# Split-product term order on the tensor engine, the feed-forward operand waits, and the schedule of the late attention steps

A Trainium2 kernel in raw Bass, reviewed for correctness before it was run.

## The reference

~~~python
import numpy as np
import jax
import jax.numpy as jnp
def _softmax(x, axis=-1):
    return jax.nn.softmax(x, axis=axis)
def _gelu(x):
    return jax.nn.gelu(x, approximate=True)
def _silu(x):
    return jax.nn.silu(x)
def _sigmoid(x):
    return jax.nn.sigmoid(x)
def _layernorm(x, axis=-1, eps=1e-05):
    m = jnp.mean(x, axis=axis, keepdims=True)
    v = jnp.var(x, axis=axis, keepdims=True)
    return (x - m) / jnp.sqrt(v + eps)
def _scatter_add(tgt, idx, src, axis=0):
    return tgt.at[idx].add(src)
def _segment_sum(src, seg, n):
    return jax.ops.segment_sum(src, seg, n)
kernel_name = 'mk_sandwich_d1_jaxref_r4_a2945f'
def setup_inputs(seed: int=0):
    np.random.seed(seed)
    _w = jnp.asarray
    def _L0_attn_setup():
        import jax, jax.numpy as jnp
        import numpy as np
        CHUNK = 64
        NORM_EPS = 1e-05
        DENOM_EPS = 1.0
        B, S, HID, H = (4, 1024, 256, 8)
        D = HID // H
        def rmsnorm(x, w, eps=NORM_EPS):
            var = jnp.mean(x * x, axis=-1, keepdims=True)
            return x * jax.lax.rsqrt(var + eps) * w
        def chunked_linear_attn(q, k, v):
            b, s, h, d = q.shape
            n = s // CHUNK
            def to_chunks(x):
                return x.reshape(b, n, CHUNK, h, d).transpose(1, 0, 3, 2, 4)
            qc, kc, vc = (to_chunks(q), to_chunks(k), to_chunks(v))
            mask = jnp.tril(jnp.ones((CHUNK, CHUNK), dtype=q.dtype))
            def step(state, inp):
                qq, kk, vv = inp
                inter = jnp.einsum('bhcd,bhde->bhce', qq, state)
                scores = jnp.einsum('bhcd,bhed->bhce', qq, kk) * mask
                intra = jnp.einsum('bhce,bhed->bhcd', scores, vv)
                state = state + jnp.einsum('bhcd,bhce->bhde', kk, vv)
                return (state, inter + intra)
            init = jnp.zeros((b, h, d, d), dtype=q.dtype)
            _, o = jax.lax.scan(step, init, (qc, kc, vc))
            return o.transpose(1, 0, 3, 2, 4).reshape(b, s, h, d)
        key = jax.random.key(seed)
        k0, k1, k2, k3, k4 = jax.random.split(key, 5)
        hidden_states = jax.random.normal(k0, (B, S, HID), dtype=jnp.float32)
        Wq = jax.random.normal(k1, (HID, HID), dtype=jnp.float32) * 0.02
        Wk = jax.random.normal(k2, (HID, HID), dtype=jnp.float32) * 0.02
        Wv = jax.random.normal(k3, (HID, HID), dtype=jnp.float32) * 0.02
        Wo = jax.random.normal(k4, (HID, HID), dtype=jnp.float32) * 0.02
        norm_w = jnp.ones((D,), dtype=jnp.float32)
        return {'hidden_states': hidden_states, 'Wq': Wq, 'Wk': Wk, 'Wv': Wv, 'Wo': Wo, 'norm_w': norm_w}
    _L0_attn_in = _L0_attn_setup()
    def _L0_ffn_setup():
        import jax, jax.numpy as jnp
        import numpy as np
        import math
        GOLDEN_CENTER = 1.0 / math.e
        GOLDEN_LOWER = 0.5 - math.log(4.0 / 3.0)
        GOLDEN_UPPER = 0.5
        B, T, D = (4, 512, 256)
        E = 8
        I = 1024 // (E // 2)
        def _routing_weights(x, Wr, temperature):
            inh = jax.nn.sigmoid(x @ Wr / temperature)
            in_zone = (inh >= GOLDEN_LOWER) & (inh <= GOLDEN_UPPER)
            dist = jnp.abs(inh - GOLDEN_CENTER)
            w = jnp.exp(-dist / 0.1) * in_zone.astype(x.dtype)
            wsum = w.sum(axis=-1, keepdims=True)
            no_expert = wsum < 1e-08
            fb = jnp.exp(-dist / 0.3)
            _, top2 = jax.lax.top_k(fb, 2)
            fb_mask = jax.nn.one_hot(top2, E, dtype=x.dtype).sum(axis=-2)
            fb_w = fb * fb_mask
            fb_w = fb_w / jnp.clip(fb_w.sum(axis=-1, keepdims=True), 1e-08)
            w = jnp.where(no_expert, fb_w, w)
            wsum = w.sum(axis=-1, keepdims=True)
            return w / jnp.clip(wsum, 1e-08)
        key = jax.random.key(seed)
        k = jax.random.split(key, 6)
        s_d = 1.0 / math.sqrt(D)
        s_i = 1.0 / math.sqrt(I)
        return {'x': jax.random.normal(k[0], (B, T, D), jnp.float32), 'Wg': jax.random.normal(k[1], (E, D, I), jnp.float32) * s_d, 'Wu': jax.random.normal(k[2], (E, D, I), jnp.float32) * s_d, 'Wd': jax.random.normal(k[3], (E, I, D), jnp.float32) * s_i, 'Wr': jax.random.normal(k[4], (D, E), jnp.float32) * s_d, 'temperature': jnp.ones((1,), jnp.float32)}
    _L0_ffn_in = _L0_ffn_setup()
    _d = {'L0_attn_hidden_states': _L0_attn_in['hidden_states'], 'L0_attn_Wq': _L0_attn_in['Wq'], 'L0_attn_Wk': _L0_attn_in['Wk'], 'L0_attn_Wv': _L0_attn_in['Wv'], 'L0_attn_Wo': _L0_attn_in['Wo'], 'L0_attn_norm_w': _L0_attn_in['norm_w'], 'L0_ffn_Wg': _L0_ffn_in['Wg'], 'L0_ffn_Wu': _L0_ffn_in['Wu'], 'L0_ffn_Wd': _L0_ffn_in['Wd'], 'L0_ffn_Wr': _L0_ffn_in['Wr'], 'L0_ffn_temperature': _L0_ffn_in['temperature']}
    _x0 = _d['L0_attn_hidden_states']
    _d['L0_attn_hidden_states'] = jax.random.normal(jax.random.fold_in(jax.random.key(seed), 1), (2, 4096, 256), dtype=_x0.dtype)
    del _x0
    return _d
def reference(L0_attn_hidden_states, L0_attn_Wq, L0_attn_Wk, L0_attn_Wv, L0_attn_Wo, L0_attn_norm_w, L0_ffn_Wg, L0_ffn_Wu, L0_ffn_Wd, L0_ffn_Wr, L0_ffn_temperature):
    def _L0_attn_ref(hidden_states, Wq, Wk, Wv, Wo, norm_w):
        import jax, jax.numpy as jnp
        import numpy as np
        CHUNK = 64
        NORM_EPS = 1e-05
        DENOM_EPS = 1.0
        B, S, HID, H = (4, 1024, 256, 8)
        D = HID // H
        def rmsnorm(x, w, eps=NORM_EPS):
            var = jnp.mean(x * x, axis=-1, keepdims=True)
            return x * jax.lax.rsqrt(var + eps) * w
        def chunked_linear_attn(q, k, v):
            b, s, h, d = q.shape
            n = s // CHUNK
            def to_chunks(x):
                return x.reshape(b, n, CHUNK, h, d).transpose(1, 0, 3, 2, 4)
            qc, kc, vc = (to_chunks(q), to_chunks(k), to_chunks(v))
            mask = jnp.tril(jnp.ones((CHUNK, CHUNK), dtype=q.dtype))
            def step(state, inp):
                qq, kk, vv = inp
                inter = jnp.einsum('bhcd,bhde->bhce', qq, state)
                scores = jnp.einsum('bhcd,bhed->bhce', qq, kk) * mask
                intra = jnp.einsum('bhce,bhed->bhcd', scores, vv)
                state = state + jnp.einsum('bhcd,bhce->bhde', kk, vv)
                return (state, inter + intra)
            init = jnp.zeros((b, h, d, d), dtype=q.dtype)
            _, o = jax.lax.scan(step, init, (qc, kc, vc))
            return o.transpose(1, 0, 3, 2, 4).reshape(b, s, h, d)
        b, s, _ = hidden_states.shape
        q = jnp.einsum('bsd,ed->bse', hidden_states, Wq).reshape(b, s, H, D)
        k = jnp.einsum('bsd,ed->bse', hidden_states, Wk).reshape(b, s, H, D)
        v = jnp.einsum('bsd,ed->bse', hidden_states, Wv).reshape(b, s, H, D)
        o = chunked_linear_attn(q, k, v)
        z = jnp.cumsum(k, axis=1)
        denom = jnp.maximum(jnp.abs(jnp.sum(q * z, axis=-1)), DENOM_EPS)[..., None]
        o = o / denom
        o = rmsnorm(o, norm_w)
        o = o.reshape(b, s, H * D)
        return jnp.einsum('bse,de->bsd', o, Wo)
    def _L0_ffn_ref(x, Wg, Wu, Wd, Wr, temperature):
        import jax, jax.numpy as jnp
        import numpy as np
        import math
        GOLDEN_CENTER = 1.0 / math.e
        GOLDEN_LOWER = 0.5 - math.log(4.0 / 3.0)
        GOLDEN_UPPER = 0.5
        B, T, D = (4, 512, 256)
        E = 8
        I = 1024 // (E // 2)
        def _routing_weights(x, Wr, temperature):
            inh = jax.nn.sigmoid(x @ Wr / temperature)
            in_zone = (inh >= GOLDEN_LOWER) & (inh <= GOLDEN_UPPER)
            dist = jnp.abs(inh - GOLDEN_CENTER)
            w = jnp.exp(-dist / 0.1) * in_zone.astype(x.dtype)
            wsum = w.sum(axis=-1, keepdims=True)
            no_expert = wsum < 1e-08
            fb = jnp.exp(-dist / 0.3)
            _, top2 = jax.lax.top_k(fb, 2)
            fb_mask = jax.nn.one_hot(top2, E, dtype=x.dtype).sum(axis=-2)
            fb_w = fb * fb_mask
            fb_w = fb_w / jnp.clip(fb_w.sum(axis=-1, keepdims=True), 1e-08)
            w = jnp.where(no_expert, fb_w, w)
            wsum = w.sum(axis=-1, keepdims=True)
            return w / jnp.clip(wsum, 1e-08)
        weights = _routing_weights(x, Wr, temperature)
        gate = jnp.einsum('btd,edi->beti', x, Wg)
        up = jnp.einsum('btd,edi->beti', x, Wu)
        h = jax.nn.silu(gate) * up
        e_out = jnp.einsum('beti,eid->betd', h, Wd)
        out = jnp.einsum('bte,betd->btd', weights, e_out)
        return out
    x = L0_attn_hidden_states
    x = x + _layernorm(_L0_attn_ref(_layernorm(x, axis=-1), L0_attn_Wq, L0_attn_Wk, L0_attn_Wv, L0_attn_Wo, L0_attn_norm_w), axis=-1)
    x = x + _layernorm(_L0_ffn_ref(_layernorm(x, axis=-1), L0_ffn_Wg, L0_ffn_Wu, L0_ffn_Wd, L0_ffn_Wr, L0_ffn_temperature), axis=-1)
    return x
_drawn_inputs = setup_inputs
def setup_inputs(seed=0):
    import zlib
    import numpy as np
    out = dict(_drawn_inputs(seed))
    spreads = {'L0_attn_norm_w': (1.0, 0.2)}
    factors = {}
    for name, (base, spread) in spreads.items():
        noise = np.random.default_rng([zlib.crc32(name.encode()), seed]).standard_normal(out[name].shape)
        drawn = base * np.exp(spread * noise) if base else spread * noise
        out[name] = jnp.asarray(drawn.astype(out[name].dtype))
    for name, factor in factors.items():
        out[name] = (out[name] * factor).astype(out[name].dtype)
    return out
~~~

## The kernel before

This version passed the check below.

Parts that the change does not touch are left out, as marked.

~~~python
import math
from contextlib import ExitStack
import concourse.bass as bass
from concourse import mybir
B, S, HID = 2, 4096, 256
H, D = 8, 32
E, INNER = 8, 256
P = 128
KT = HID // P
HG = H * D // P
HPG = H // HG
MT = INNER // P
CHUNK = P
ROWS = 256
BLOCKS = S // ROWS
TILES = B * ROWS // P
TOK = TILES * P
VA = D + 1
GV = HPG * VA
LN_EPS = 1e-5
RMS_EPS = 1e-5
DENOM_EPS = 1.0
CENTER = 1.0 / math.e
LOWER = 0.5 - math.log(4.0 / 3.0)
UPPER = 0.5
TINY = 1e-8
STEPS = [
    [("xt", 0), ("xt", 1)],
    [("kv", 0), ("q", 0)],
    [("q", 1)],
    [("kt", 0), ("kv", 1)],
    [("s", 0, 0)],
    [("s", 0, 1), ("kt", 1)],
    [("o", 0), ("su", 0)],
    [("s", 1, 0), ("kv", 2), ("keep_x1",)],
    [("s", 1, 1), ("norm_stats", 0)],
    [("o", 1), ("su", 1), ("kt", 2), ("norm_apply", 0)],
    [("s", 2, 0), ("ot", 0)],
    [("s", 2, 1), ("norm_stats", 1), ("kv", 3)],
    [("o", 2), ("su", 2), ("kt", 3), ("norm_apply", 1)],
    [("s", 3, 0), ("ot", 1)],
    [("s", 3, 1), ("norm_stats", 2), ("wo", 0)],
    [("o", 3), ("su", 3), ("norm_apply", 2), ("ln2_stats", 0)],
    [("norm_stats", 3), ("ot", 2), ("ln2_apply", 0)],
    [("norm_apply", 3), ("ln2_add", 0), ("ln3_stats", 0)],
    [("ot", 3), ("ln3_apply", 0)],
    [("wo", 1)],
    [("ln2_stats", 1)],
    [("ln2_apply", 1)],
    [("ft", 0), ("ln2_add", 1), ("ln3_stats", 1)],
    [],
    [("ln3_apply", 1)],
    [("ft", 1)],
    [("ft_out", 0), ("ft_out", 1)],
    [],
]
ROUTER = ("r",)
PSUM_STEPS = [s for after in STEPS for s in after if s[0] in ("xt", "q", "kv", "kt", "s", "o", "su", "ot", "wo", "ft")]
PSUM_STEPS.append(ROUTER)
NUMBER = {s: n for n, s in enumerate(PSUM_STEPS)}
N_PSUM = len(PSUM_STEPS)
def build_program(nc, x, wq_t, wkv_t, wo_t, norm_w, wg, wu, wd, wr, temperature, out):
    f32, f32r = mybir.dt.float32, mybir.dt.float32r
    ALU, ACT, AX = mybir.AluOpType, mybir.ActivationFunctionType, mybir.AxisListType
    ctx = ExitStack()
    with ctx:
        def sb(name, shape, dt=f32):
            return ctx.enter_context(nc.sbuf_tensor(name, shape, dt))
        def sem(name):
            return ctx.enter_context(nc.semaphore(name))
        w_hi = sb("w_hi", [P, 3 * E, 2, 256], f32r)
        w_lo = sb("w_lo", [P, 3 * E, 2, 256], f32r)
        wq_hi, wq_lo = sb("wq_hi", [P, KT, HID], f32r), sb("wq_lo", [P, KT, HID], f32r)
        wkv_hi, wkv_lo = sb("wkv_hi", [P, KT, 2 * HID], f32r), sb("wkv_lo", [P, KT, 2 * HID], f32r)
        wo_hi, wo_lo = sb("wo_hi", [P, HG, HID], f32r), sb("wo_lo", [P, HG, HID], f32r)
        wr_raw = sb("wr_raw", [P, KT, E])
        wr_hl = sb("wr_hl", [P, KT, 2 * E], f32r)
        wr_h0 = sb("wr_h0", [P, KT, 2 * E], f32r)
        nw = sb("nw", [P, HG])
        temp = sb("temp", [P, 1])
        half_inv_t = sb("half_inv_t", [P, 1])
        xs = sb("xs", [P, TILES, HID])
        rows = sb("rows", [P, TILES, HID])
        xt_hi, xt_lo = sb("xt_hi", [P, KT, TOK], f32r), sb("xt_lo", [P, KT, TOK], f32r)
        q_t = sb("q_t", [P, HG, TOK])
        k_sb = sb("k_sb", [P, TILES, H * D])
        v_sb = sb("v_sb", [P, TILES, H, VA])
        kz = sb("kz", [P, HG, HPG, P])
        prob = sb("prob", [P, H, P])
        fin = prob[:, :, :].rearrange("p (t a) n -> p t (a n)", t=TILES)
        state = sb("state", [P, B, HG, GV])
        state_add = sb("state_add", [P, HG, GV])
        o_sb = sb("o_sb", [P, 2, H, VA])
        o_sq = sb("o_sq", [P, H, VA])
        o_n = sb("o_n", [P, 2, H, D])
        ot_hi, ot_lo = (xt[:, 0, :].rearrange("p (a g n) -> p a g n", a=2, g=HG) for xt in (xt_hi, xt_lo))
        x1 = sb("x1", [P, TILES, HID])
        ft_hi, ft_lo = sb("ft_hi", [P, KT, TOK], f32r), sb("ft_lo", [P, KT, TOK], f32r)
        h_hi, h_lo = sb("h_hi", [P, 2, MT, TOK], f32r), sb("h_lo", [P, 2, MT, TOK], f32r)
        NSTAGE = 6
        late = sb("late", [P, NSTAGE * 512])
        h_f = late[:, 0:1024].rearrange("p (m n) -> p m n", m=MT)
        acc = late[:, 1024:2048].rearrange("p (t n) -> p t n", t=TILES)
        x1_kept = late[:, 2048:3072].rearrange("p (t n) -> p t n", t=TILES)
        bn1, bn2, bn3, bn4 = (sb(f"bn{n}", [P, TILES, 6]) for n in (1, 2, 3, 4))
        mv1, mv2, mv3, mv4 = (sb(f"mv{n}", [P, TILES, 2]) for n in (1, 2, 3, 4))
        var1, var2, var3, var4 = (sb(f"var{n}", [P, TILES]) for n in (1, 2, 3, 4))
        rstd1, rstd2, rstd3, rstd4 = (sb(f"rstd{n}", [P, TILES]) for n in (1, 2, 3, 4))
        shift1, shift2, shift3, shift4 = (sb(f"shift{n}", [P, TILES]) for n in (1, 2, 3, 4))
        den2, ssq = sb("den2", [P, H]), sb("ssq", [P, H])
        rms_in, rms_f = sb("rms_in", [P, H]), sb("rms_f", [P, 2, H])
        ident = sb("ident", [P, P])
        causal = sb("causal", [P, 1, P])
        diag = sb("diag", [P, 1, HPG, VA])
        before = sb("before", [P, 1, E, E])
        minus_half, minus_one = sb("minus_half", [P, H]), sb("minus_one", [P, TILES])
        euler = sb("euler", [P, TILES, E])
        rz = sb("rz", [P, TILES, 2, E])
        logit, tanh, inh = (sb(n, [P, TILES, E]) for n in ("logit", "tanh", "inh"))
        off, neg_off, dist, zone, zone2 = (sb(n, [P, TILES, E]) for n in ("off", "neg_off", "dist", "zone", "zone2"))
        expo, fallback, cube, rank = (sb(n, [P, TILES, E]) for n in ("expo", "fallback", "cube", "rank"))
        nearer, as_near = sb("nearer", [P, TILES, E, E]), sb("as_near", [P, TILES, E, E])
        kinds = sb("kinds", [P, 2, TILES, E])
        sums, guarded, chosen = (sb(n, [P, 2, TILES]) for n in ("sums", "guarded", "chosen"))
        route = sb("route", [P, TILES, E])
        def bank(name):
            return ctx.enter_context(nc.psum_tensor(name, [P, 512], f32))
# ... lines 128 to 136 left out
        xn_ready = counter("xn_ready", 1)
        xt_hi_ready = counter("xt_hi_ready", KT)
        xt_ready = counter("xt_ready", KT)
        q_ready = counter("q_ready", HG)
        k_ready = counter("k_ready", TILES)
# ... lines 142 to 158 left out
        x1_copied = counter("x1_copied", 1)
        ft_hi_ready = counter("ft_hi_ready", 2)
        ft_ready = counter("ft_ready", 2)
        moments_ready = [counter(f"moments{n}_ready", k) for n, k in ((1, 1), (2, 2), (3, 2), (4, 1))]
        rstd_ready = [counter(f"rstd{n}_ready", k) for n, k in ((1, 1), (2, 2), (3, 2), (4, 1))]
# ... lines 164 to 189 left out
        def reach(eng, count, block, k):
            s, per_block, first = count
            base, offset = block
            value = offset * per_block + k + first
            if isinstance(base, int):
                if base * per_block + value > first:
                    eng.wait_ge(s, base * per_block + value)
            else:
                eng.wait_ge(s, base * per_block + value)
        READ_OUT = {ROUTER: (rz_copied, 1)}
        for n in range(KT):
            READ_OUT["xt", n] = (xt_ready, n + 1)
        for n in range(HG):
            READ_OUT["q", n] = (q_ready, n + 1)
        for t in range(TILES):
            READ_OUT["kv", t] = (v_ready, t + 1)
            READ_OUT["kt", t] = (kz_ready, t + 1)
            for g in range(HG):
                READ_OUT["s", t, g] = (prob_ready, HG * t + g + 1)
            READ_OUT["o", t] = (o_copied, t + 1)
            READ_OUT["su", t] = (su_read, t + 1)
            READ_OUT["ot", t] = (ot_ready, t + 1)
        for p in range(2):
            READ_OUT["wo", p] = (wo_copied, p + 1)
            READ_OUT["ft", p] = (ft_ready, p + 1)
        def att_bank(step):
            return att_ps[NUMBER[step] % 2]
        UNITS = 3 * E
        def unit_src(u):
            return (wg, wu, wd)[u % 3][u // 3, :, :].rearrange("(k p) n -> p k n", p=P)
        def stage(u):
            n = (u + 4) % NSTAGE
            return n, late[:, 512 * n:512 * n + 512].rearrange("p (k n) -> p k n", k=2)
        wq_raw = late[:, 0:512].rearrange("p (k n) -> p k n", k=KT)
        wkv_raw = late[:, 512:1536].rearrange("p (k n) -> p k n", k=KT)
        wo_raw = late[:, 1536:2048].rearrange("p (k n) -> p k n", k=HG)
        ATT_W = 3
        def rows_of(dram, b, row):
            return dram[b, bass.ds(row, ROWS), :].rearrange("(c p) n -> p c n", p=P)
        def tiles_of(tensor, b):
            return tensor[:, b:TILES:B, :]
        block_scope = ctx.enter_context(nc.Block())
        @block_scope.sync
        def _(sp):
            def load_x(row):
                for b in range(B):
                    sp.dma_start(tiles_of(xs, b), rows_of(x, b, row)).then_inc(x_loaded[0], 16)
            def store_out(block, row):
                reach(sp, out_ready, block, 1)
                for b in range(B):
                    sp.dma_start(rows_of(out, b, row), tiles_of(x1_kept, b)).then_inc(out_stored[0], 16)
            sp.sem_inc(out_stored[0], out_stored[2])
            load_x(0)
            sp.dma_start(wq_raw, wq_t.rearrange("(k p) n -> p k n", p=P)).then_inc(att_w_loaded[0], 16)
            sp.dma_start(wkv_raw, wkv_t.rearrange("(k p) n -> p k n", p=P)).then_inc(att_w_loaded[1], 16)
            sp.dma_start(nw[:, :], norm_w).then_inc(small_loaded, 16)
            sp.dma_start(wr_raw[:, :, :], wr.rearrange("(k p) n -> p k n", p=P)).then_inc(small_loaded, 16)
            sp.dma_start(temp[:, :], temperature.partition_broadcast(P)).then_inc(small_loaded, 16)
            sp.dma_start(wo_raw, wo_t.rearrange("(k p) n -> p k n", p=P)).then_inc(att_w_loaded[2], 16)
            for u in range(UNITS):
                n, slot = stage(u)
                if u >= 2:
                    sp.wait_ge(w_ready, {2: 1, 3: 2, 4: 2, 5: 3}.get(u, ATT_W + u - NSTAGE + 1))
                sp.dma_start(slot, unit_src(u)).then_inc(stage_loaded[n], 16)
            reach(sp, x1_ready, (0, 0), 2)
            load_x(ROWS)
            with sp.Fori(1, BLOCKS - 1) as i:
                reach(sp, x1_ready, (i, 0), 2)
                load_x(i * ROWS + ROWS)
                store_out((i, -1), i * ROWS - ROWS)
            store_out((BLOCKS - 2, 0), (BLOCKS - 2) * ROWS)
            store_out((BLOCKS - 1, 0), (BLOCKS - 1) * ROWS)
            reach(sp, out_stored, (BLOCKS, 0), 0)
        @block_scope.tensor
        def _(pe):
            def products(dst, pairs, start=True, stop=True):
                terms = [t for (l_hi, l_lo), (r_hi, r_lo) in pairs
                         for t in ((l_hi, r_hi), (l_hi, r_lo), (l_lo, r_hi))]
                for n, (lhs, rhs) in enumerate(terms):
                    last = nc.tensor.matmul(dst, lhs, rhs, start=start and n == 0, stop=stop and n == len(terms) - 1)
                return last
            def att_step(step, a):
                if step not in NUMBER:
                    return
                kind, dst, number = step[0], att_bank(step), NUMBER[step]
                before_it = [m for m in range(number) if m % 2 == number % 2]
                if before_it:
                    reach(pe, READ_OUT[PSUM_STEPS[before_it[-1]]][0], a, READ_OUT[PSUM_STEPS[before_it[-1]]][1])
                else:
                    m = max(m for m in range(N_PSUM) if m % 2 == number % 2)
                    count, k = READ_OUT[PSUM_STEPS[m]]
                    reach(pe, count, (a[0], a[1] - 1), k)
                if kind == "xt":
                    k = step[1]
                    reach(pe, xn_ready, a, 1)
                    for t in range(TILES):
                        last = nc.tensor.transpose(dst[:, t * P:t * P + P], rows[:, t, k * P:k * P + P], ident[:, :])
                elif kind == "q":
                    g = step[1]
                    reach(pe, xt_ready, a, KT)
                    last = products(dst[:, :], [((wq_hi[:, k, g * P:g * P + P], wq_lo[:, k, g * P:g * P + P]),
                                                 (xt_hi[:, k, :], xt_lo[:, k, :])) for k in range(KT)])
                elif kind == "kv":
                    t = slice(step[1] * P, step[1] * P + P)
                    reach(pe, xt_ready, a, KT)
                    last = products(dst[:, :], [((xt_hi[:, k, t], xt_lo[:, k, t]), (wkv_hi[:, k, :], wkv_lo[:, k, :]))
                                                for k in range(KT)])
                elif kind == "kt":
                    t = step[1]
                    reach(pe, k_ready, a, t + 1)
                    for g in range(HG):
                        last = nc.tensor.transpose(dst[:, g * P:g * P + P], k_sb[:, t, g * P:g * P + P], ident[:, :])
                elif kind == "s":
                    t, g = step[1:]
                    reach(pe, q_ready, a, g + 1)
                    reach(pe, kz_ready, a, t + 1)
                    for j in range(HPG):
                        last = nc.tensor.matmul(dst[:, j * P:j * P + P], kz[:, g, j, :], q_t[:, g, t * P:t * P + P],
                                                start=True, stop=True)
                elif kind == "o":
                    t = step[1]
                    reach(pe, prob_ready, a, HG * t + HG)
                    reach(pe, v_ready, a, t + 1)
                    reach(pe, state_ready, a, t - B + 1)
                    for g in range(HG):
                        nc.tensor.matmul(dst[:, g * GV:g * GV + GV], q_t[:, g, t * P:t * P + P], state[:, t % B, g, :],
                                         start=True, stop=False)
                        for j in range(HPG):
                            h = g * HPG + j
                            last = nc.tensor.matmul(dst[:, h * VA:h * VA + VA], prob[:, h, :], v_sb[:, t, h, :],
                                                    start=False, stop=j == HPG - 1)
                elif kind == "su":
                    t = step[1]
                    for g in range(HG):
                        last = nc.tensor.matmul(dst[:, g * GV:g * GV + GV], k_sb[:, t, g * P:g * P + P],
                                                v_sb[:, t, g * HPG:g * HPG + HPG, :], start=True, stop=True)
                elif kind == "ot":
                    t = step[1]
                    reach(pe, on_ready, a, t + 1)
                    for g in range(HG):
                        last = nc.tensor.transpose(dst[:, g * P:g * P + P], o_n[:, t % 2, g * HPG:g * HPG + HPG, :],
                                                   ident[:, :])
                elif kind == "wo":
                    p = step[1]
                    reach(pe, ot_ready, a, 2 * p + 2)
                    for t in range(2):
                        last = products(dst[:, t * HID:t * HID + HID],
                                        [((ot_hi[:, t, g, :], ot_lo[:, t, g, :]), (wo_hi[:, g, :], wo_lo[:, g, :]))
                                         for g in range(HG)])
                elif kind == "ft":
                    p = step[1]
                    reach(pe, x1n_ready, a, p + 1)
                    for k in range(KT):
                        for t in range(2):
                            c = (2 * k + t) * P
                            last = nc.tensor.transpose(dst[:, c:c + P], rows[:, 2 * p + t, k * P:k * P + P], ident[:, :])
                elif kind == "r":
                    reach(pe, ft_ready, a, 2)
                    for t in range(TILES):
                        cols, ts = dst[:, t * 2 * E:(t + 1) * 2 * E], slice(t * P, t * P + P)
                        for k in range(KT):
                            nc.tensor.matmul(cols, ft_hi[:, k, ts], wr_hl[:, k, :], start=k == 0, stop=False)
                            last = nc.tensor.matmul(cols, ft_lo[:, k, ts], wr_h0[:, k, :], start=False, stop=k == KT - 1)
                last.then_inc(att_done[0], 1)
            def up(e, m, f):
                reach(pe, ft_ready, f, 2)
                reach(pe, h_ready, f, 2 * e + m - 1)
                c = slice(m * P, m * P + P)
                for n, dst in ((0, gate_ps[m]), (1, up_ps[m])):
                    last = products(dst[:, :], [((w_hi[:, 3 * e + n, k, c], w_lo[:, 3 * e + n, k, c]),
                                                 (ft_hi[:, k, :], ft_lo[:, k, :])) for k in range(KT)])
                last.then_inc(up_done[0], 1)
            def down(e, p, f):
                reach(pe, h_lo_ready, f, 2 * e + 2)
                reach(pe, down_read, f, 2 * e + p - 1)
                for t in range(2):
                    c = slice((2 * p + t) * P, (2 * p + t) * P + P)
                    last = products(down_ps[p][:, t * HID:t * HID + HID],
                                    [((h_hi[:, e % 2, m, c], h_lo[:, e % 2, m, c]),
                                      (w_hi[:, 3 * e + 2, m, :], w_lo[:, 3 * e + 2, m, :])) for m in range(MT)])
                last.then_inc(down_done[0], 1)
            def attention(n, a):
                for step in STEPS[n]:
                    att_step(step, a)
            def first_expert(a, f):
                attention(0, a)
                for m in range(MT):
                    up(1, m, f)
                    if m > 0:
                        attention(2 * m, a)
                    down(0, m, f)
                    attention(2 * m + 1, a)
            def rest(a, f):
                for e in range(2, E - 1):
                    for m in range(MT):
                        up(e, m, f)
                        attention(4 * e - 4 + 2 * m, a)
                        down(e - 1, m, f)
                        attention(4 * e - 3 + 2 * m, a)
                up(E - 1, 0, f)
                up(E - 1, 1, f)
                down(E - 2, 0, f)
                for n in range(4 * E - 8, 4 * E - 4):
                    attention(n, a)
                down(E - 2, 1, f)
                up(0, 0, a)
                att_step(ROUTER, a)
                down(E - 1, 0, f)
                up(0, 1, a)
                down(E - 1, 1, f)
            pe.wait_ge(const_ready, 1)
            pe.wait_ge(w_ready, ATT_W)
            for n in range(len(STEPS)):
                attention(n, (0, 0))
            pe.wait_ge(wr_ready, 1)
            att_step(ROUTER, (0, 0))
            pe.wait_ge(w_ready, ATT_W + UNITS)
            up(0, 0, (0, 0))
            up(0, 1, (0, 0))
            first_expert((1, 0), (0, 0))
            with pe.Fori(1, BLOCKS - 1) as i:
                rest((i, 0), (i, -1))
                first_expert((i, 1), (i, 0))
            rest((BLOCKS - 1, 0), (BLOCKS - 2, 0))
            f = (BLOCKS - 1, 0)
            for e in range(1, E):
                for m in range(MT):
                    up(e, m, f)
                    down(e - 1, m, f)
            down(E - 1, 0, f)
            down(E - 1, 1, f)
        @block_scope.scalar
        def _(act):
            def copy(dst, src):
                return nc.scalar.activation(dst, src, ACT.Copy)
            def ln_apply(n, k, a, dst, src, tiles, shift, rstd):
                reach(act, rstd_ready[n - 1], a, k)
                for t in tiles:
                    last = nc.scalar.activation(dst[:, t, :], src[:, t, :], ACT.Identity, bias=shift[:, t:t + 1],
                                                scale=rstd[:, t:t + 1])
                return last
            def normalise_x(a):
                ln_apply(1, 1, a, rows, xs, range(TILES), shift1, rstd1).then_inc(xn_ready[0], 1)
            def normalise_out(f):
                ln_apply(4, 1, f, fin, fin, range(TILES), shift4, rstd4).then_inc(fin_ready[0], 1)
            def att_step(step, a):
                kind = step[0]
                if step in NUMBER and kind not in ("s", "su", "ft"):
                    reach(act, att_done, a, NUMBER[step] + 1)
                    src = att_bank(step)
# ... lines 440 to 453 left out
                elif kind == "o":
# ... lines 455 to 460 left out
                    nc.scalar.activation(o_sq[:, :, :], o_sb[:, t % 2, :, :], ACT.Square).then_inc(o_squared[0], 1)
                elif kind == "ot":
                    t = step[1]
                    copy(ot_hi[:, t % 2, :, :], src[:, 0:HG * P].rearrange("p (g n) -> p g n", g=HG))\
# ... lines 465 to 469 left out
                elif kind == "ft_out":
                    p = step[1]
                    reach(act, att_done, a, NUMBER["ft", p] + 1)
                    reach(act, up_done, a, 0)
                    copy(ft_hi[:, :, p * 2 * P:(p + 1) * 2 * P], att_bank(("ft", p))[:, :].rearrange("p (k n) -> p k n", k=KT))\
                        .then_inc(ft_hi_ready[0], 1)
                elif kind == "ln2_apply":
                    p = step[1]
                    ln_apply(2, p + 1, a, rows, rows, range(2 * p, 2 * p + 2), shift2, rstd2).then_inc(ln2_applied[0], 1)
                elif kind == "ln3_apply":
                    p = step[1]
                    ln_apply(3, p + 1, a, rows, x1, range(2 * p, 2 * p + 2), shift3, rstd3).then_inc(x1n_ready[0], 1)
# ... lines 482 to 498 left out
            def high(e, m, f):
                reach(act, h_ready, f, 2 * e + m + 1)
                reach(act, down_done, f, 2 * e - 2)
                copy(h_hi[:, e % 2, m, :], h_f[:, m, :]).then_inc(h_hi_ready[0], 1)
            def attention(n, a, f=None):
                for step in STEPS[n]:
                    if step[0] == "keep_x1":
                        if f is not None:
                            keep_x1(f)
                    else:
# ... lines 509 to 523 left out
            def first_expert(a, f, done):
                if a is not None:
                    attention(0, a, f)
                silu(1, 0, f)
                high(1, 0, f)
                if a is not None:
                    attention(1, a, f)
                if done is not None:
                    normalise_out(done)
                if a is not None:
                    attention(2, a, f)
                silu(1, 1, f)
                high(1, 1, f)
                if a is not None:
                    attention(3, a, f)
            def rest(a, f, more=True):
                for e in range(2, E - 1):
                    for m in range(MT):
# ... lines 542 to 561 left out
            normalise_x((0, 0))
            for n in range(len(STEPS)):
                attention(n, (0, 0))
                if n < UNITS:
# ... lines 566 to 574 left out
            high(0, 1, (0, 0))
            first_expert((1, 0), (0, 0), None)
            with act.Fori(1, BLOCKS - 1) as i:
                rest((i, 0), (i, -1))
                first_expert((i, 1), (i, 0), (i, -1))
            rest((BLOCKS - 1, 0), (BLOCKS - 2, 0), more=False)
            f = (BLOCKS - 1, 0)
            first_expert(None, f, (BLOCKS - 2, 0))
            keep_x1(f)
            for e in range(2, E):
# ... lines 585 to 589 left out
        def _(dve):
            def settle(ins):
                ins.then_inc(dve_own, 1)
                dve.wait_ge(dve_own, 1).then_inc(dve_own, -1)
            def low(dst, src, high_part):
                return nc.vector.tensor_tensor(dst, src, high_part.bitcast(f32), ALU.subtract)
            def ln_stats(n, src, tiles, bn, mv):
                for t in tiles:
# ... lines 598 to 605 left out
            def att_step(step, a):
# ... lines 607 to 634 left out
                elif kind == "norm_apply":
                    t = step[1]
                    reach(dve, rms_ready, a, t + 1)
                    if t >= 2:
                        reach(dve, att_done, a, NUMBER["ot", t - 2] + 1)
                    nc.vector.tensor_tensor(o_n[:, t % 2, :, :], o_sb[:, t % 2, :, 0:D],
                                            rms_f[:, t % 2, :].unsqueeze(2).broadcast_to([P, H, D]), ALU.mult)\
                        .then_inc(on_ready[0], 1)
                elif kind == "ot":
                    t = step[1]
                    reach(dve, ot_hi_ready, a, t + 1)
                    low(ot_lo[:, t % 2, :, :], att_bank(step)[:, 0:HG * P].rearrange("p (g n) -> p g n", g=HG),
                        ot_hi[:, t % 2, :, :]).then_inc(ot_ready[0], 1)
                elif kind == "ln2_stats":
                    p = step[1]
                    reach(dve, wo_copied, a, p + 1)
                    ln_stats(2, rows, range(2 * p, 2 * p + 2), bn2, mv2)
                elif kind == "ln2_add":
                    p = step[1]
                    ts = slice(2 * p, 2 * p + 2)
                    reach(dve, ln2_applied, a, p + 1)
                    reach(dve, x1_copied, a, 0)
                    nc.vector.tensor_tensor(x1[:, ts, :], rows[:, ts, :], xs[:, ts, :], ALU.add).then_inc(x1_ready[0], 1)
                elif kind == "ln3_stats":
                    p = step[1]
                    reach(dve, x1_ready, a, p + 1)
                    ln_stats(3, x1, range(2 * p, 2 * p + 2), bn3, mv3)
                elif kind == "ft_out":
                    p = step[1]
                    c = slice(p * 2 * P, (p + 1) * 2 * P)
                    reach(dve, ft_hi_ready, a, p + 1)
                    low(ft_lo[:, :, c], att_bank(("ft", p))[:, :].rearrange("p (k n) -> p k n", k=KT), ft_hi[:, :, c])\
                        .then_inc(ft_ready[0], 1)
            def hidden(e, m, f):
                reach(dve, silu_ready, f, 2 * e + m + 1)
# ... lines 670 to 673 left out
            def add_down(e, p, f):
# ... lines 675 to 677 left out
                for n in range(2):
                    t, src = 2 * p + n, down_ps[p][:, n * HID:(n + 1) * HID]
                    if e == 0:
                        last = nc.vector.tensor_scalar(acc[:, t, :], src, route[:, t, e:e + 1], None, ALU.mult)
                    else:
                        dst = fin if e == E - 1 else acc
                        last = nc.vector.scalar_tensor_tensor(dst[:, t, :], src, route[:, t, e:e + 1], acc[:, t, :],
                                                              ALU.mult, ALU.add)
                last.then_inc(down_read[0], 1)
# ... lines 687 to 704 left out
            def route_weights(a):
# ... lines 706 to 712 left out
                settle(nc.vector.tensor_reduce(sums[:, :, :], kinds[:, :, :, :], AX.X, ALU.add))
                nc.vector.tensor_scalar(chosen[:, 0, :], sums[:, 0, :], TINY, None, ALU.is_ge)
                nc.vector.tensor_scalar(chosen[:, 1, :], sums[:, 0, :], TINY, None, ALU.is_lt)
                settle(nc.vector.tensor_scalar(guarded[:, :, :], sums[:, :, :], TINY, None, ALU.max))
                settle(nc.vector.reciprocal(guarded[:, :, :], guarded[:, :, :]))
                settle(nc.vector.tensor_tensor(guarded[:, :, :], guarded[:, :, :], chosen[:, :, :], ALU.mult))
# ... lines 719 to 735 left out
            for g in range(HG):
                last = nc.vector.tensor_scalar(wo_raw[:, g, :], wo_raw[:, g, :], nw[:, g:g + 1], None, ALU.mult)
            last.then_inc(wo_scaled, 1)
            dve.wait_ge(w_hi_ready, 1)
# ... lines 740 to 746 left out
            settle(nc.vector.reciprocal(half_inv_t[:, :], temp[:, :]))
            nc.vector.tensor_scalar(half_inv_t[:, :], half_inv_t[:, :], 0.5, None, ALU.mult).then_inc(temp_ready, 1)
            dve.wait_ge(const_ready, 1)
            def first_expert(a, f, done):
                if a is not None:
                    attention(0, a)
                hidden(1, 0, f)
                low_hidden(1, 0, f)
                if done is not None:
                    out_stats(done)
                route_rank(f)
# ... lines 758 to 761 left out
                add_down(0, 1, f)
                if done is not None:
                    out_add(done)
            def rest(a, f, more=True):
                for e in range(2, E - 1):
                    for m in range(MT):
# ... lines 768 to 784 left out
                for m in range(MT):
                    hidden(0, m, a)
                    low_hidden(0, m, a)
                    add_down(E - 1, m, f)
            for n in range(len(STEPS)):
                attention(n, (0, 0))
                if n < UNITS:
                    low_of_unit(n)
            x_stats((1, 0))
            for m in range(MT):
                hidden(0, m, (0, 0))
                low_hidden(0, m, (0, 0))
            first_expert((1, 0), (0, 0), None)
            with dve.Fori(1, BLOCKS - 1) as i:
                rest((i, 0), (i, -1))
                first_expert((i, 1), (i, 0), (i, -1))
            rest((BLOCKS - 1, 0), (BLOCKS - 2, 0), more=False)
            f = (BLOCKS - 1, 0)
            first_expert(None, f, (BLOCKS - 2, 0))
            for e in range(2, E):
                for m in range(MT):
# ... lines 806 to 813 left out
        def _(pool):
# ... lines 815 to 817 left out
            def inverse_root(n, k, tiles, a, mv, var, rstd, shift):
                ones = minus_one[:, tiles]
                reach(pool, moments_ready[n - 1], a, k)
                nc.gpsimd.tensor_tensor(shift[:, tiles], mv[:, tiles, 0], ones, ALU.mult)
                settle(nc.gpsimd.tensor_scalar(var[:, tiles], mv[:, tiles, 1], LN_EPS, None, ALU.add))
                settle(nc.gpsimd.tensor_tensor(rstd[:, tiles], var[:, tiles], minus_half[:, tiles], ALU.pow))
                nc.gpsimd.tensor_tensor(shift[:, tiles], shift[:, tiles], rstd[:, tiles], ALU.mult)\
# ... lines 825 to 829 left out
            def att_step(step, a):
                kind = step[0]
                if kind == "ln2_stats":
                    p = step[1]
                    inverse_root(2, p + 1, slice(2 * p, 2 * p + 2), a, mv2, var2, rstd2, shift2)
                elif kind == "ln3_stats":
                    p = step[1]
                    inverse_root(3, p + 1, slice(2 * p, 2 * p + 2), a, mv3, var3, rstd3, shift3)
# ... lines 838 to 846 left out
            def routing(a):
                reach(pool, tanh_ready, a, 1)
                settle(nc.gpsimd.tensor_tensor(inh[:, :, :], tanh[:, :, :],
                                               minus_one[:, :].unsqueeze(2).broadcast_to([P, TILES, E]), ALU.subtract))
                settle(nc.gpsimd.tensor_scalar(inh[:, :, :], inh[:, :, :], 0.5, None, ALU.mult))
                settle(nc.gpsimd.tensor_scalar(off[:, :, :], inh[:, :, :], CENTER, None, ALU.subtract))
                nc.gpsimd.tensor_scalar(neg_off[:, :, :], off[:, :, :], -1.0, 0.0, ALU.mult, ALU.max)
                settle(nc.gpsimd.tensor_scalar(off[:, :, :], off[:, :, :], 0.0, None, ALU.max))
                reach(pool, route_ready, a, 0)
                nc.gpsimd.tensor_tensor(dist[:, :, :], off[:, :, :], neg_off[:, :, :], ALU.add).then_inc(dist_ready[0], 1)
                nc.gpsimd.tensor_scalar(zone2[:, :, :], inh[:, :, :], UPPER, None, ALU.is_le)
                settle(nc.gpsimd.tensor_scalar(zone[:, :, :], inh[:, :, :], LOWER, None, ALU.is_ge))
                nc.gpsimd.tensor_tensor(zone[:, :, :], zone[:, :, :], zone2[:, :, :], ALU.mult)
                settle(nc.gpsimd.tensor_scalar(expo[:, :, :], dist[:, :, :], -1.0 / 0.3, None, ALU.mult))
                nc.gpsimd.tensor_tensor(fallback[:, :, :], euler[:, :, :], expo[:, :, :], ALU.pow)\
                    .then_inc(fallback_ready[0], 1)
# ... lines 863 to 883 left out
            x_root((0, 0))
            for n in range(len(STEPS)):
                attention(n, (0, 0))
            router_logit((0, 0))
# ... lines 888 to 891 left out
            with pool.Fori(1, BLOCKS - 1) as i:
                for n in range(4, len(STEPS)):
                    attention(n, (i, 0))
                x_root((i, 1))
# ... lines 896 to 898 left out
                for n in range(4):
                    attention(n, (i, 1))
            for n in range(4, len(STEPS)):
                attention(n, (BLOCKS - 1, 0))
            router_logit((BLOCKS - 1, 0))
# ... lines 904 to 906 left out
def kernel(L0_attn_hidden_states, L0_attn_Wq, L0_attn_Wk, L0_attn_Wv, L0_attn_Wo, L0_attn_norm_w,
# ... lines 908 to 912 left out
    layouts = {
# ... lines 914 to 917 left out
        "norm_w": np.tile(L0_attn_norm_w, H).reshape(HG, P).T,
# ... lines 919 to 926 left out
    for name, a in layouts.items():
        a = np.ascontiguousarray(a)
        arrays[f"in_{name}"] = a
        args.append(nc.dram_tensor(f"in_{name}", a.shape, _mybir.dt.from_np(a.dtype), kind="ExternalInput").ap())
    args.append(nc.dram_tensor("out_rows", (B, S, HID), _mybir.dt.float32, kind="ExternalOutput").ap())
# ... lines 932 to 935 left out
~~~

## The change

The change lets the gate and up matmuls of an expert begin as soon as the high half of the normalised, transposed tokens exists. Each split product is reordered so that every term using the high right-hand part comes first, and the wait for the low part sits just before the terms that read it. The tail of the attention schedule is also spread out: the first half's third layer norm runs ahead of the last `ot` step, and the second half's layer-norm steps before `ln3_apply 1` each move one slot later. The aim is less idle time on the tensor engine around `ft_out`, with the same arithmetic.

~~~diff
--- before.py
+++ after.py
@@ -42,14 +42,14 @@
     [("s", 3, 1), ("norm_stats", 2), ("wo", 0)],
     [("o", 3), ("su", 3), ("norm_apply", 2), ("ln2_stats", 0)],
     [("norm_stats", 3), ("ot", 2), ("ln2_apply", 0)],
     [("norm_apply", 3), ("ln2_add", 0), ("ln3_stats", 0)],
-    [("ot", 3), ("ln3_apply", 0)],
+    [("ln3_apply", 0)],
+    [("ot", 3)],
     [("wo", 1)],
     [("ln2_stats", 1)],
-    [("ln2_apply", 1)],
-    [("ft", 0), ("ln2_add", 1), ("ln3_stats", 1)],
-    [],
+    [("ft", 0), ("ln2_apply", 1)],
+    [("ln2_add", 1), ("ln3_stats", 1)],
     [("ln3_apply", 1)],
     [("ft", 1)],
     [("ft_out", 0), ("ft_out", 1)],
     [],
@@ -261,13 +261,15 @@
             store_out((BLOCKS - 1, 0), (BLOCKS - 1) * ROWS)
             reach(sp, out_stored, (BLOCKS, 0), 0)
         @block_scope.tensor
         def _(pe):
-            def products(dst, pairs, start=True, stop=True):
-                terms = [t for (l_hi, l_lo), (r_hi, r_lo) in pairs
-                         for t in ((l_hi, r_hi), (l_hi, r_lo), (l_lo, r_hi))]
-                for n, (lhs, rhs) in enumerate(terms):
-                    last = nc.tensor.matmul(dst, lhs, rhs, start=start and n == 0, stop=stop and n == len(terms) - 1)
+            def products(dst, pairs, before_low=None):
+                terms = [(lhs, r_hi) for lhs_parts, (r_hi, _) in pairs for lhs in lhs_parts]
+                low_terms = [(l_hi, r_lo) for (l_hi, _), (_, r_lo) in pairs]
+                for n, (lhs, rhs) in enumerate(terms + low_terms):
+                    if n == len(terms) and before_low:
+                        before_low()
+                    last = nc.tensor.matmul(dst, lhs, rhs, start=n == 0, stop=n == len(terms + low_terms) - 1)
                 return last
             def att_step(step, a):
                 if step not in NUMBER:
                     return
@@ -351,14 +353,15 @@
                             nc.tensor.matmul(cols, ft_hi[:, k, ts], wr_hl[:, k, :], start=k == 0, stop=False)
                             last = nc.tensor.matmul(cols, ft_lo[:, k, ts], wr_h0[:, k, :], start=False, stop=k == KT - 1)
                 last.then_inc(att_done[0], 1)
             def up(e, m, f):
-                reach(pe, ft_ready, f, 2)
+                reach(pe, ft_hi_ready, f, 2)
                 reach(pe, h_ready, f, 2 * e + m - 1)
                 c = slice(m * P, m * P + P)
                 for n, dst in ((0, gate_ps[m]), (1, up_ps[m])):
                     last = products(dst[:, :], [((w_hi[:, 3 * e + n, k, c], w_lo[:, 3 * e + n, k, c]),
-                                                 (ft_hi[:, k, :], ft_lo[:, k, :])) for k in range(KT)])
+                                                 (ft_hi[:, k, :], ft_lo[:, k, :])) for k in range(KT)],
+                                    before_low=lambda: reach(pe, ft_ready, f, 2))
                 last.then_inc(up_done[0], 1)
             def down(e, p, f):
                 reach(pe, h_lo_ready, f, 2 * e + 2)
                 reach(pe, down_read, f, 2 * e + p - 1)
~~~

## The check

The check is the build for the chip, then a run in the instruction-level simulator with its race detector on. The run must end, and the outputs must be finite and agree with the reference within bounds. The ways it can end:

A. it passes
B. a data race: two accesses to the same memory (SBUF, PSUM or DRAM) that nothing orders, a PSUM bank conflict among them
C. a semaphore race: a wait that different increments can meet, or an increment or clear that is not ordered with a wait and can change what the wait sees
D. deadlock or hang: instructions wait on each other for ever, whether the build finds the cycle, the simulator stops, or the run times out
E. NaN or inf turns up in an output or on the way
F. wrong values: finite, but they differ from the reference by more than the check allows
G. a read of memory that was never written or still holds another tile's data, or an access out of bounds
H. the build refuses the kernel: no space, an operand or instruction that the hardware rules do not allow, or a check of the builder such as low-precision accumulation
I. the chip stops the program with an error

## The review, before the run

**`ft_hi` and `ft_lo` into `up` (read after write).** ACT writes `ft_hi` and increments `ft_hi_ready` twice per block. DVE writes `ft_lo` and increments `ft_ready` twice per block. `up` now opens with `reach(pe, ft_hi_ready, f, 2)`. The terms before `n == len(terms)` read only `w_hi`, `w_lo` and `ft_hi`. `before_low` then waits on `ft_ready` for 2 before the first `ft_lo` read, in both the gate and the up product. In the loop with `f = (i, -1)` both waits are for 2i, which is the total after block i-1. In the prologue they are for 2.

**Overwrite of `ft_hi` and `ft_lo`.** ACT's `ft_out` waits on `up_done, a, 0`, the total after all 16 `up` calls of the previous block. `up_done` is raised by the last matmul of the second product, a low term, so every `ft_lo` read is covered. DVE writes `ft_lo` only after `ft_hi_ready`, so it follows `up_done` as well. The router reads both halves and precedes later `up` calls on PE. `ft_hi_ready` cannot run ahead while an old `up` still waits on it, and only ACT increments it.

**What the earlier wait might have protected besides `ft`.** `up(0, 0, a)` can now write `gate_ps[0]` while DVE still reads the `ft` banks. These are different banks. Reuse of `gate_ps` is still held by `h_ready, f, 2 * e + m - 1`; for e=m=0 that is `hidden(7, 0)` of the previous block. The router keeps its own `ft_ready, a, 2`.

**`products`.** For KT=2 it emits hi·hi and lo·hi for each k, then two hi·lo terms: six in all, the same set as before. `start` falls on n=0 and `stop` on n=5. All visible callers drop `start` and `stop`, and the tensor block is shown whole. A wait inside a group is harmless, because no other matmul touches that bank in between. The PSUM page of the Trainium skill says a start clears bits over the whole bank; the two groups in each `down_ps` or `wo` bank still run one after the other.

**PSUM step numbering.** The PSUM sequence is unchanged: `ot 2`=31, `ot 3`=32, `wo 1`=33, `ft 0`=34, `ft 1`=35, router=36. Parity, `READ_OUT` and the `att_done` targets therefore stay as they were. `STEPS` still has 28 entries, so `4 * E - 4` and `range(4 * E - 8, ...)` fit.

**Schedule cycles, step by step.**
- `ln3_apply 0` (18) needs `ln3_stats 0` (17).
- `ot 3` (19) needs `norm_apply 3` (17).
- `wo 1` (20) needs `ot_ready` 4 (19).
- `ln2_stats 1` (21) needs the `wo 1` copy (20).
- `ln2_apply 1` (22) needs Pool at 21.
- `ft 0` (22) needs `x1n_ready` 1 (18).
- `ln2_add 1` and `ln3_stats 1` (23) need 22.
- `ln3_apply 1` (24) needs 23, and `ft 1` (25) needs 24.

Nothing waits on a later step. The moved kinds use the odd or even slots that other steps of their kind already used: `ot 1` at 13, `wo 0` at 14, `ln2_stats 0` at 15.

**`rows`, `ot_hi`, `xs`.** `ln3_apply 0` overwrites tiles 0 and 1 after `ln2_add 0`, through `x1_ready`, the moments and `rstd3`. `wo 1` writes tiles 2 and 3. `ot 3` fills half 1 of `ot_hi` after `wo 0` on the in-order PE. `load_x` still waits on `x1_ready` 2.

**Least trusted place.** This is the position of `x_stats` for the next block in DVE's `rest`, in lines not shown. `ln2_add 1` moved from step 22 to 23. An `x_stats` between those two would wait for a load that itself waits on step 23. The prologue puts `x_stats` after all steps, and Pool's `x_root` also follows all steps, so an early position is unlikely.

**Numerics.** Only the fp32 summation order differs. A token within rounding of the `LOWER` or `UPPER` zone edge could flip its expert, a small risk that existed before.

Shapes, dtypes and memory allocations are untouched, and every new read is of written data.

Chances: A 92%, B 2%, C 1%, D 2%, E 0.5%, F 1.5%, G 0.3%, H 0.5%, I 0.2%.

Forecast: A

## The result

The version passed the check.

## Which parts matter

Each of these was run through the same check:

- the change without its part at lines 46 to 51 (from `[("ot", 3), ("ln3_apply", 0)],`) of the kernel before: passed the check
- the change without its part at lines 355 to 355 (from `reach(pe, ft_ready, f, 2)`) of the kernel before: passed the check

## Why

**`ft_lo` in `up`.** This was the riskiest place. The opening wait of `up` is now only `reach(pe, ft_hi_ready, f, 2)`. Safety rests on two lines:

- `terms = [(lhs, r_hi) for lhs_parts, (r_hi, _) in pairs for lhs in lhs_parts]` puts no low right-hand part among the early terms.
- `if n == len(terms) and before_low:` runs the `ft_ready` wait before the first term that reads one.

With KT = 2 there are four early terms and two low terms, so the wait stands before the fifth matmul.

The deferred wait matters in one call.

- In `rest`, `up(0, 0, a)` comes before `att_step(ROUTER, a)`. With a = (i, 0) its waits are for 2i + 2, the total after block i, so DVE may still be writing `ft_lo`.
- Every other `up` of that block follows the router on the in-order tensor engine, and the router itself waits `reach(pe, ft_ready, a, 2)`.
- In the prologue the router also precedes `up(0, 0, (0, 0))`.

Without `before_low`, the race would therefore sit in `up(0, 0, a)`, between its `ft_lo` reads and DVE's `low(ft_lo[:, :, c], ...)`. It could not show in the prologue (not run). Keeping the old term order, hi·hi, hi·lo, lo·hi, with a wait before the fifth matmul would read `ft_lo` at the second (not run).

**Reuse of `ft_hi` and `ft_lo`.** ACT holds `reach(act, up_done, a, 0)` before it writes `ft_hi`, and DVE follows through `ft_hi_ready`. `up_done` hangs on the last matmul of the second product, which is a low term, so it covers all reads of both halves. Hanging it on the last high term would have left `ft_lo` reads uncovered (not run).

**PSUM.** `up(0, 0, a)` can now start while DVE reads the `ft` banks, but it writes `gate_ps[0]` and `up_ps[0]`. Those are guarded by `reach(pe, h_ready, f, 2 * e + m - 1)`. For e = m = 0 this asks for all but one of the previous block's 16 `hidden` calls, so `hidden(7, 0)`, the last user of the m = 0 banks, is done. `start=n == 0` and the final `stop` still bracket six terms.

**No new wait cycle.** The wait on `ft_ready` is the old one moved later, and DVE's `ft_out` depends on ACT's copy of `ft_hi`, not on this `up`.

**Schedule.** The PSUM steps keep their order (`ot 2` = 31 to router = 36), so bank parity, `READ_OUT` and `att_done` targets do not move. `STEPS` still has 28 entries. Each moved step follows its producer: `ln3_stats 0` at 17 before `ln3_apply 0` at 18, `ln2_stats 1` at 21 before `ln2_apply 1` at 22, and `ln2_add 1` at 23 before `ln3_apply 1` at 24. At step 22, `ft 0` reads tiles 0 and 1 of `rows` while `ln2_apply 1` writes tiles 2 and 3. Putting `ft 0` ahead of `wo 1` would have renumbered both and changed their banks (not run).

**What the runs decide.** The whole change passed. It also passed with the old schedule, and with the old opening wait in `up`. So neither part needs the other to pass this check, and the reordered products pass it under either opening wait.

**What they do not settle.** No run drops `before_low`, so its necessity is read from the code. No run shows a time.

## On a chip

A simulator pass leaves open whether the tensor engine idles less and whether routing at the `LOWER` and `UPPER` edges stays the same on silicon; nothing shown measures either. The PSUM page of the Trainium skill says the chip does not arbitrate two engines on one bank and quadrant but raises an error, so the new overlap of `up(0, 0, a)` with DVE's `ft` reads rests on `gate_ps`, `up_ps` and `att_ps` being different banks.

## The review in hindsight

The forecast was right. The deciding step was "The terms before `n == len(terms)` read only `w_hi`, `w_lo` and `ft_hi`", followed by the check that `up_done` "is raised by the last matmul of the second product, a low term". With the `before_low` wait, these close both the read after write and the overwrite.

One real weakness is the choice of numbers. The review counted "In the loop with `f = (i, -1)` both waits are for 2i". Those calls sit behind the router's own `ft_ready` wait on the same engine, so their waits are already met. The call that can run early is `up(0, 0, a)` with a = (i, 0), where the waits are for 2i + 2. The review named that call only for its PSUM banks and did not work out its count. The conclusion holds because the same code serves both calls.

The place it trusted least, `x_stats` in lines left out, was a fair doubt about the moved `ln2_add 1`. The pass closed it, and the run with the old schedule passed too.

## What to carry to other kernels

When a wait is moved later so that part of an operand can be used early, list every read between the old place and the new one and check that none touches the late part. Then find the call where the wait actually blocks, and count the semaphore there too, not just at calls that an earlier wait already covers. Check also that the signal which frees the operand for overwriting hangs on the last read in the new order. When schedule rows move, recount the numbered steps, since banks and wait targets here derive from that order.
